# A change to a kernel

A Trainium2 kernel in Tile. Each change is traced through the code before it is run; then its result is given, and at the end why.

## The kernel

This version passes the check below. Parts that the changes do not touch are left out, as marked.

~~~python
import math
from contextlib import ExitStack, contextmanager
import numpy as np
import concourse.bass as bass
import concourse.tile as tile
from concourse import mybir
from concourse._compat import with_exitstack
F32 = mybir.dt.float32
BF16 = mybir.dt.bfloat16
I32 = mybir.dt.int32
AF = mybir.ActivationFunctionType
ALU = mybir.AluOpType
AX = mybir.AxisListType
PSUM = bass.MemoryType.PSUM
P = 128
S = 64
C = 4
B = 8
GT = C * P
NEG = -1.0e30
MAGIC = 12582912.0
E = 8
_CONST = {}
def _constants():
    p = np.arange(P)
    parts = []
    def put(name, a):
        a = np.asarray(a, np.float32)
        at = sum(x.shape[1] for x in parts)
        _CONST[name] = slice(at, at + a.shape[1])
        parts.append(a)
    put("ident", np.eye(P))
    put("causal", np.where(np.arange(S)[None, :] <= (p % S)[:, None], 0.0, NEG))
    head = p // 8
    qgroup = (head >> 3) * 2 + ((head >> 1) & 1)
    kgroup = ((head >> 2) & 1) * 2 + (head & 1)
    put("mq", (qgroup[:, None] == np.arange(4)[None, :]) / math.sqrt(8.0))
    put("mk", kgroup[:, None] == np.arange(4)[None, :])
    put("parity", (p // S)[:, None] == (np.arange(16) & 1)[None, :])
    put("iota", np.broadcast_to(np.arange(S), (P, S)))
    put("rel", np.broadcast_to(np.arange(5), (P, 5)))
    put("rank", np.broadcast_to(E - np.arange(E), (P, E)))
    put("nhalf", np.full((P, C), -0.5))
    put("ones", np.ones((P, P)))
    return np.concatenate(parts, axis=1).astype(np.float32)
_CONSTANTS = _constants()
@with_exitstack
def tile_decoder(ctx: ExitStack, tc: tile.TileContext, w: dict, const: bass.AP, out: bass.AP, layers: int = 3):
    nc = tc.nc
    V, A, G, T = nc.vector, nc.scalar, nc.gpsimd, nc.tensor
    n_seq = w["x"].shape[0]
    NG = n_seq // B
    NC = NG * C
    assert n_seq % B == 0 and NC <= P
    cpool = ctx.enter_context(tc.tile_pool(name="cpool", bufs=1))
    small = ctx.enter_context(tc.tile_pool(name="small", bufs=3))
    psum = ctx.enter_context(tc.tile_pool(name="psum", bufs=1, space=PSUM))
    dram = ctx.enter_context(tc.tile_pool(name="dram", bufs=1, space=bass.MemoryType.DRAM))
    BANKS = {"a": 3, "b": 3, "c": 2}
    PIPELINE = {"u": 2, "fT": 6, "qm": 3, "km": 2, "sco": 5, "pT": 2, "o": 2, "sel": 2, "r2": 2, "r2T": 2, "ctxT": 5}
    BUFS = {}
    counter = [0]
    pools = {}
    @contextmanager
    def layer_pools(name, side, bufs=2):
        with ExitStack() as scope:
            mp = scope.enter_context(tc.tile_pool(name=f"{name}_w", bufs=1, side=side))
            pools["work"] = scope.enter_context(tc.tile_pool(name=f"{name}_t", bufs=bufs, side=side))
            yield mp
    def bank(tag, dtype=F32):
        counter[0] += 1
        return psum.tile([P, 512], dtype, tag=tag, bufs=BANKS[tag], name=f"ps{tag}{counter[0]}")
    def mm(o, lhsT, rhs, start=True, stop=True):
        T.matmul(o, lhsT=lhsT, rhs=rhs, start=start, stop=stop)
    def evac(i, o, src):
        if i % 2:
            A.copy(o, src)
        else:
            V.tensor_copy(o, src)
    def sm(shape, name, bufs=None):
        counter[0] += 1
        return small.tile(shape, F32, tag=name, name=f"{name}_{counter[0]}", bufs=bufs)
    def wk(shape, name, dtype=F32, bufs=None):
        counter[0] += 1
        return pools["work"].tile(shape, dtype, tag=name, name=f"{name}_{counter[0]}", bufs=bufs)
    xf = w["x"].rearrange("b s d -> (b s) d")
    of = out.rearrange("b s d -> (b s) d")
    cf = w["ctx_1024"].rearrange("b s d -> (b s) d")
    def tokens(ap, g):
        return ap[g * GT : (g + 1) * GT, :].rearrange("(c p) d -> p c d", p=P)
    cst = cpool.tile([P, const.shape[1]], F32, tag="cst", name="cst")
    nc.sync.dma_start(cst, const)
    k = {name: cst[:, at] for name, at in _CONST.items()}
    ident = k["ident"]
    identb = cpool.tile([P, P], BF16, tag="identb", name="identb")
    V.tensor_copy(identb, ident)
    xs = []
    for g in range(NG):
        xg = cpool.tile([P, C, P], F32, tag=f"x{g}", name=f"x{g}")
        nc.sync.dma_start(xg, tokens(xf, g))
        xs.append(xg)
    ctxT = [None] * NG
    rows = [
        ("norm1_w", w["L0_attn_norm1_w"]),
        ("norm2_w", w["L0_attn_norm2_w"]),
        ("gate_w", w["L0_attn_norm_gate_w"]),
        ("conv_b", w["L0_attn_conv_b"][0:256]),
        ("mlp_b1", w["L0_attn_mlp_b1"]),
        ("qkv_b", w["L1_attn_Wqkv_b"]),
        ("conv1_b", w["L1_attn_conv_b"]),
        ("moe_b1", w["L1_ffn_b1"].rearrange("e h -> (e h)")),
    ]
    n_rows = sum(v.shape[0] // P for _, v in rows)
    vrow = cpool.tile([n_rows, P], F32, tag="vrow", name="vrow")
    vec = {}
    at = 0
    vcol = cpool.tile([P, n_rows], F32, tag="vcol", name="vcol")
    for name, v in rows:
        r = v.shape[0] // P
        nc.sync.dma_start(vrow[at : at + r, :], v.rearrange("(r p) -> r p", p=P))
        vec[name] = vcol[:, at : at + r]
        at += r
    pv = bank("a")
    T.transpose(pv[:, :n_rows], vrow, ident[:n_rows, :n_rows])
    V.tensor_copy(vcol, pv[:, :n_rows])
    def broadcast(pool, name, ap, n):
        t = pool.tile([P, n], F32, tag=f"bc_{name}", name=f"bc_{name}")
        nc.sync.dma_start(t, ap.partition_broadcast(P))
        return t
    def load(name, shape, ap, pool):
        t = pool.tile(shape, F32, tag=name, name=name)
        nc.sync.dma_start(t, ap)
        return t
    def in_turns(stages):
        running = [[start, i, 0, 0, None] for i, (_, _, start, _, _) in enumerate(stages)]
        while running:
            r = min(running)
            _, i, n, j, unit = r
            function, units, start, distance, pieces = stages[i]
            unit = function(n) if unit is None else unit
            if next(unit, running) is running:
                n, j, unit = n + 1, -1, None
            if n == units:
                running.remove(r)
            else:
                j += 1
                r[:] = start + distance * (n + j / pieces), i, n, j, unit
    def rsqrt(o, src, mul, eps):
        t = sm([P, C], "rsq")
        G.tensor_scalar(t, src, mul, eps, ALU.mult, ALU.add)
        G.tensor_tensor(o, t, k["nhalf"], ALU.pow)
    def moments(X):
        mv = sm([P, C, 2], "mv")
        st = sm([P, C, 6], "st")
        for c in range(C):
            V.bn_stats(st[:, c, :], X[:, c, :])
            V.bn_aggr(mv[:, c, :], st[:, c, :])
        return mv
    def layernorm(X):
        mv = moments(X)
        rstd = sm([P, C], "rstd")
        rsqrt(rstd, mv[:, :, 1], 1.0, 1e-5)
        u = wk([P, C, P], "u", bufs=BUFS.get("u"))
        for c in range(C):
            V.tensor_scalar(u[:, c, :], X[:, c, :], mv[:, c, 0:1], rstd[:, c : c + 1], ALU.subtract, ALU.mult)
        return u
    def transposed(X, name, i=0, tag="a"):
        pt = bank(tag)
        for c in range(C):
            T.transpose(pt[:, c * P : (c + 1) * P], X[:, c, :], ident)
        o = wk([P, GT], name, bufs=BUFS.get(name))
        evac(i, o, pt)
        return o
    def weight_T(o, src, n, i=0):
        pt = bank("a")
        for r in range(n):
            T.transpose(pt[:, r * P : (r + 1) * P], src[:, r, :], ident)
        evac(i, o, pt[:, : n * P].rearrange("p (r d) -> p r d", d=P))
    def mamba():
        with layer_pools("mamba", "left") as mp:
            def mt(shape, name):
                return mp.tile(shape, F32, tag=name, name=name)
# ... lines 183 to 191 left out
            for i in range(2):
                rows, of = slice(32 * i, 32 * i + 16), slice(256 + 16 * i, 272 + 16 * i)
                V.tensor_copy(wbc[:, rows], win[:, 512 + 16 * i : 528 + 16 * i])
                nc.sync.dma_start(tbc[rows, :], w["L0_attn_conv_w"][of, :])
                nc.sync.dma_start(bcb[rows, :], w["L0_attn_conv_b"][of].unsqueeze(1))
            wout = load("wout", [P, 2, P], w["L0_attn_W_out"].rearrange("(b p) d -> p b d", p=P), mp)
            for b in range(2):
# ... lines 199 to 212 left out
            steps = dram.tile([NC * 4, P], F32, tag="steps", name="steps")
            nega = mt([P, 4], "nega")
            A.activation(nega, alog, AF.Exp)
            V.tensor_scalar(nega, nega, -1.0, None, ALU.mult)
            V.tensor_copy(eye4, ident.unsqueeze(1).to_broadcast([P, 4, P]))
            NB = 4 if NG % 4 == 0 else 1
            hT, mvs, r1s, dts = {}, {}, {}, {}
            def prepare(n):
                M = NB * C
                dt = wk([P, M, 4], "dt", bufs=3)
                for i in range(NB):
                    g = n * NB + i
                    X = xs[g]
# ... lines 226 to 239 left out
                    for c in range(C):
                        V.tensor_scalar(
                            h[:, c, :], X[:, c, :], mv[:, c, 0:1], rs[:, c : c + 1], ALU.subtract, ALU.mult
                        )
                    yield
                    pt = bank("a")
                    for c in range(C):
                        T.transpose(pt[:, c * P : (c + 1) * P], h[:, c, :], ident)
                    ht = wk([P, GT], "hT", bufs=2 * NB + 1)
                    A.copy(ht, pt)
# ... lines 250 to 252 left out
                    V.tensor_tensor(
                        dt[:, i * C : (i + 1) * C, :],
                        pd[:, : C * 4].rearrange("p (c h) -> p c h", h=4),
                        dtb.unsqueeze(1).to_broadcast([P, C, 4]),
                        ALU.add,
                    )
# ... lines 259 to 261 left out
                A.activation(e1, dt, AF.Abs)
                A.activation(e1, e1, AF.Exp, scale=-1.0)
                wp = wk([P, M, 4], "wp")
                V.tensor_scalar(wp, e1, 1.0, None, ALU.add)
# ... lines 266 to 268 left out
                V.tensor_scalar(fix, wp, -1.0, None, ALU.add)
                V.tensor_tensor(fix, e1, fix, ALU.subtract)
                V.reciprocal(wp, wp)
                V.tensor_tensor(fix, fix, wp, ALU.mult)
                V.tensor_tensor(lw, lw, fix, ALU.add)
                V.tensor_scalar(dt, dt, 0.0, None, ALU.max)
                V.tensor_tensor(dt, dt, lw, ALU.add)
                a = wk([P, M, 4], "a")
                V.tensor_tensor(a, dt, nega.unsqueeze(1).to_broadcast([P, M, 4]), ALU.mult)
                A.activation(a, a, AF.Exp)
                pt = bank("a")
                T.transpose(pt[: M * 4, 0:P], a.rearrange("p n h -> p (n h)"), ident)
                rows = wk([P, P], "arows")
                V.tensor_copy(rows[: M * 4], pt[: M * 4, 0:P])
                V.memset(rows[: M * 4].rearrange("p (b s) -> p b s", s=S)[:, :, 0:1], 0.0)
                nc.sync.dma_start(steps[n * M * 4 : (n + 1) * M * 4, :], rows[: M * 4])
            def conv(o, y, raw, n, tap, bias):
                r3 = raw.rearrange("p (b s) -> p b s", s=S)
                y3 = y.rearrange("p (b s) -> p b s", s=S)
                A.activation(y[:n], raw[:n], AF.Identity, scale=tap[:, 2:3], bias=bias)
                for t, d in ((1, 1), (0, 2)):
                    V.scalar_tensor_tensor(
                        y3[:n, :, d:S], r3[:n, :, 0 : S - d], tap[:, t : t + 1], y3[:n, :, d:S], ALU.mult, ALU.add
                    )
                for p0, p1, at in o:
                    A.activation(at, y[p0:p1], AF.Silu)
            parts, rows_of = {}, {}
            def scan(da, c):
                V.tensor_tensor_scan(
                    da[:, c, :], da[:, c, :], eye4.rearrange("p h t -> p (h t)"), 0.0, ALU.mult, ALU.add
                )
# ... lines 300 to 329 left out
            def recur(g):
# ... lines 331 to 378 left out
                X = xs[g]
# ... lines 380 to 421 left out
    def pointers(mp):
        def nat(key):
            t = wk([P, P], "natw", bufs=2)
            nc.sync.dma_start(t, w[f"L0_xattn_{key}"])
            return t
# ... lines 427 to 436 left out
        woT = mp.tile([P, 1, P], F32, tag="woT", name="woT")
        weight_T(woT, nat("Wout").unsqueeze(1), 1)
        wqk = mp.tile([P, 2, P], F32, tag="wqk", name="wqk")
        wvo = mp.tile([P, 2, P], F32, tag="wvo", name="wvo")
# ... lines 441 to 446 left out
        pi = mp.tile([NC, P], I32, tag="pi", name="pi")
        nc.sync.dma_start(pi, w["itok_BxS_0_4092"].rearrange("(c b) s -> c (b s)", b=2))
        pf = mp.tile([NC, P], F32, tag="pf", name="pf")
# ... lines 450 to 452 left out
        idx = mp.tile([P, 3, NC], F32, tag="idx", name="idx")
# ... lines 454 to 457 left out
        def group(g):
# ... lines 459 to 477 left out
            for half in range(2):
                pvo = bank("b")
                for j in range(4):
                    b = half * 4 + j
                    for i in range(2):
                        mm(
                            pvo[i * S : (i + 1) * S, j * P : (j + 1) * P],
                            ctxT[g][:, b * S : (b + 1) * S],
                            wvo[:, i, :],
                        )
# ... lines 488 to 490 left out
            for n in range(3):
                V.tensor_tensor(
                    hot[:, n],
                    k["iota"].unsqueeze(1).to_broadcast([P, C, S]),
                    idx[:, n, g * C : (g + 1) * C].unsqueeze(2).to_broadcast([P, C, S]),
                    ALU.is_equal,
                )
            rid = sm([P, C], "rid")
            pick = wk([P, C, S], "pick")
            V.tensor_tensor(pick, idg, hot[:, 0], ALU.mult)
            V.tensor_reduce(rid, pick, AX.X, ALU.add)
            yield
            uT = transposed(layernorm(xs[g]), "fT", 1)
            yield
            psc = bank("c")
            for b in range(B):
                mm(
                    psc[(b % 2) * S : (b % 2) * S + S, (b // 2) * P : (b // 2) * P + P],
                    uT[:, b * S : (b + 1) * S],
                    kT[:, b].rearrange("p i s -> p (i s)"),
                )
            s3 = sm([P, 3, 2, C], "s3")
            sc4 = psc.rearrange("p (c i s) -> p c i s", c=C, i=2)
            for n in range(3):
                sel = wk([P, 2, C, S], "sel", bufs=BUFS["sel"])
                V.tensor_tensor(
                    sel,
                    sc4.rearrange("p c i s -> p i c s"),
                    hot[:, n].unsqueeze(1).to_broadcast([P, 2, C, S]),
                    ALU.mult,
                )
                V.tensor_reduce(s3[:, n], sel, AX.X, ALU.add)
            yield
            rel, v1, v2 = (s3[:, n, 0, :] for n in range(3))
            cand = sm([P, 6, C], "cand")
            msk = sm([P, 6, C], "msk")
            dif = sm([P, C], "dif")
            V.tensor_tensor(cand[:, 0], v1, v2, ALU.add)
            V.tensor_tensor(cand[:, 1], v1, v2, ALU.max)
            V.tensor_scalar(cand[:, 2], v1, -1.0, None, ALU.mult)
            V.tensor_tensor(cand[:, 3], cand[:, 2], v2, ALU.max)
            V.tensor_tensor(dif, v1, v2, ALU.subtract)
            V.scalar_tensor_tensor(cand[:, 4], dif, -1.0, dif, ALU.mult, ALU.max)
            V.tensor_copy(cand[:, 5], rel)
            V.tensor_tensor(
                msk[:, 0:5],
                rid.unsqueeze(1).to_broadcast([P, 5, C]),
                k["rel"].unsqueeze(2).to_broadcast([P, 5, C]),
                ALU.is_equal,
            )
            V.tensor_reduce(msk[:, 5], msk[:, 0:5].rearrange("p r c -> p c r"), AX.X, ALU.add)
            V.tensor_scalar(msk[:, 5], msk[:, 5], -1.0, 1.0, ALU.mult, ALU.add)
            V.tensor_tensor(cand, cand, msk, ALU.mult)
            V.tensor_reduce(s3[:, 0, 0, :], cand.rearrange("p r c -> p c r"), AX.X, ALU.add)
            yield
            by = s3.rearrange("p n i c -> p (i c) n")
            m3 = sm([P, 2 * C], "m3")
            V.tensor_reduce(m3, by, AX.X, ALU.max)
            s3f = s3.rearrange("p n i c -> p n (i c)")
            V.tensor_tensor(s3f, s3f, m3.unsqueeze(1).to_broadcast([P, 3, 2 * C]), ALU.subtract)
            A.activation(s3f, s3f, AF.Exp)
            V.tensor_reduce(m3, by, AX.X, ALU.add)
            V.reciprocal(m3, m3)
            V.tensor_tensor(s3f, s3f, m3.unsqueeze(1).to_broadcast([P, 3, 2 * C]), ALU.mult)
            yield
            att = wk([P, C, 2, S], "att")
            tmp = [att, wk([P, C, 2, S], "att1"), wk([P, C, 2, S], "att2")]
            for i in range(2):
                for n in range(3):
                    (G if n == 1 else V).tensor_tensor(
                        tmp[n][:, :, i, :],
                        hot[:, n],
                        s3[:, n, i, :].unsqueeze(2).to_broadcast([P, C, S]),
                        ALU.mult,
                    )
            G.tensor_tensor(att, att, tmp[1], ALU.add)
            G.tensor_tensor(att, att, tmp[2], ALU.add)
            yield
            aT = transposed(att.rearrange("p c i s -> p c (i s)"), "fT", 1, "b")
            po = bank("c")
            for b in range(B):
# ... lines 572 to 576 left out
            V.tensor_tensor(xs[g], xs[g], po.rearrange("p (c d) -> p c d", c=C), ALU.add)
        return group
    def ternary(mp):
        b1 = broadcast(mp, "ffn_b1", w["L0_ffn_b1"], 512)
        b2 = broadcast(mp, "ffn_b2", w["L0_ffn_b2"], P)
        def ternary_weight(name, nat):
            tot = sm([P, 1], "wtot")
            V.tensor_reduce(tot, nat, AX.XY, ALU.add, apply_absolute_value=True)
            pw = bank("a")
            mm(pw[:, 0:1], k["ones"], tot)
            ws = mp.tile([P, 1], F32, tag=f"ws{name}", name=f"ws{name}")
            V.tensor_scalar(ws, pw[:, 0:1], 1.0 / 65536.0, 1e-5, ALU.mult, ALU.max)
            rw = sm([P, 1], "rw")
            V.reciprocal(rw, ws)
            V.tensor_scalar(nat, nat, rw, MAGIC, ALU.mult, ALU.add)
            V.tensor_scalar(nat, nat, -MAGIC, 1.0, ALU.add, ALU.min)
            q = wk([P, 4, P], "r", BF16)
            V.tensor_scalar(q, nat, -1.0, None, ALU.max)
            pt = bank("b", BF16)
            for r in range(4):
                T.transpose(pt[:, r * P : (r + 1) * P], q[:, r, :], identb)
            qT = mp.tile([P, 4, P], BF16, tag=f"qT{name}", name=f"qT{name}")
            V.tensor_copy(qT, pt.rearrange("p (r d) -> p r d", d=P))
            V.tensor_scalar(ws, ws, 1.0 / 127.0, None, ALU.mult)
            return qT, ws
        def natural(ap):
            t = wk([P, 4, P], "sco", bufs=BUFS["sco"])
            nc.sync.dma_start(t, ap)
            return t
        q1, ws1 = ternary_weight("1", natural(w["L0_ffn_W1"].rearrange("(b p) d -> p b d", p=P)))
        q2, ws2 = ternary_weight("2", natural(w["L0_ffn_W2"].rearrange("d (b h) -> d b h", b=4)))
        def scales(mx, ws):
            V.tensor_scalar(mx, mx, 1e-5, None, ALU.max)
            inv = sm([P, C], "inv")
            V.reciprocal(inv, mx)
            V.tensor_scalar(inv, inv, 127.0, None, ALU.mult)
            back = sm([P, C], "back")
            V.tensor_scalar(back, mx, ws, None, ALU.mult)
            return inv, back
        def group(g):
            u = layernorm(xs[g])
            yield
            mx = sm([P, C], "mx")
            V.tensor_reduce(mx, u, AX.X, ALU.max, apply_absolute_value=True)
            inv, back = scales(mx, ws1)
            for c in range(C):
                V.tensor_scalar(u[:, c, :], u[:, c, :], inv[:, c : c + 1], MAGIC, ALU.mult, ALU.add)
# ... lines 624 to 639 left out
            yield
            mx2 = sm([P, C], "mx")
            V.tensor_reduce(mx2, h, AX.X, ALU.max, apply_absolute_value=True)
            inv2, back2 = scales(mx2, ws2)
            G.tensor_tensor(xs[g], xs[g], b2.unsqueeze(1).to_broadcast([P, C, P]), ALU.add)
            po = bank("c")
            for c in range(C):
                V.tensor_scalar(h[:, c, :], h[:, c, :], inv2[:, c : c + 1], MAGIC, ALU.mult, ALU.add)
                r2 = wk([P, 512], "r2", BF16, bufs=BUFS["r2"])
                V.tensor_scalar(r2, h[:, c, :], -MAGIC, None, ALU.add)
                pt = bank("b", BF16)
                for b in range(4):
                    T.transpose(pt[:, b * P : (b + 1) * P], r2[:, b * P : (b + 1) * P], identb)
                r2T = wk([P, 512], "r2T", BF16, bufs=BUFS["r2T"])
                A.copy(r2T, pt)
                for b in range(4):
                    mm(po[:, c * P : (c + 1) * P], r2T[:, b * P : (b + 1) * P], q2[:, b, :], b == 0, b == 3)
                yield
            for c in range(C):
                V.scalar_tensor_tensor(
                    xs[g][:, c, :],
                    po[:, c * P : (c + 1) * P],
                    back2[:, c : c + 1],
                    xs[g][:, c, :],
                    ALU.mult,
                    ALU.add,
                )
        return group
    def spread(o, src, scale, bias, engines):
        s3 = src.rearrange("p (b s) -> p b s", s=S)
        for i in range(4):
            if engines[i] == "a":
                A.activation(
                    o[:, :, i, :],
                    s3,
                    AF.Identity,
                    scale=scale[:, i : i + 1],
                    bias=0.0 if bias is None else bias[:, i : i + 1],
                )
            elif bias is None:
                V.tensor_scalar(o[:, :, i, :], s3, scale[:, i : i + 1], None, ALU.mult)
            else:
                V.tensor_scalar(o[:, :, i, :], s3, scale[:, i : i + 1], bias[:, i : i + 1], ALU.mult, ALU.add)
    def values(v9, srcT, wv):
        for half in range(2):
            pvv = bank("a")
            for j in range(4):
                b = half * 4 + j
                for i in range(2):
                    mm(pvv[i * S : (i + 1) * S, j * P : (j + 1) * P], srcT[:, b * S : (b + 1) * S], wv)
            V.tensor_tensor(
                v9[:, half * 4 : half * 4 + 4, :, 0:8],
                pvv.rearrange("p (b h d) -> p b h d", b=4, h=16),
                k["parity"].unsqueeze(1).unsqueeze(3).to_broadcast([P, 4, 16, 8]),
                ALU.mult,
            )
    def attend(qm, km, v9, mask):
        o = wk([P, C, 16, 8], "o", bufs=BUFS["o"])
        def weights(b):
            psc = bank("b")
            for gg in range(2):
                mm(
                    psc[:, gg * 256 : (gg + 1) * 256],
                    qm[:, b, 2 * gg : 2 * gg + 2, :].rearrange("p g q -> p (g q)"),
                    km[:, b].rearrange("p j s -> p (j s)"),
                )
            sco = wk([P, 8, S], "sco", bufs=BUFS["sco"])
            V.tensor_tensor(
                sco,
                psc.rearrange("p (h s) -> p h s", s=S),
                mask(b).unsqueeze(1).to_broadcast([P, 8, S]),
                ALU.add,
            )
            mx = sm([P, 8], "amx", bufs=6)
            V.tensor_reduce(mx, sco, AX.X, ALU.max)
            G.tensor_tensor(sco, sco, mx.unsqueeze(2).to_broadcast([P, 8, S]), ALU.subtract)
            A.activation(sco, sco, AF.Exp)
            return sco
        def means(b, sco, pav):
            ppt = bank("a")
            for i in range(4):
                T.transpose(
                    ppt[:, i * P : (i + 1) * P],
                    sco[:, 2 * i : 2 * i + 2, :].rearrange("p j s -> p (j s)"),
                    ident,
                )
            pT = wk([P, 512], "pT", bufs=BUFS["pT"])
            A.copy(pT, ppt)
            half = b % 2
            for i in range(4):
                for g2 in range(2):
                    n = i * 2 + g2
                    mm(
                        pav[half * S : (half + 1) * S, n * 18 : (n + 1) * 18],
                        pT[:, i * P + g2 * S : i * P + (g2 + 1) * S],
                        v9[:, b, 2 * n : 2 * n + 2, :].rearrange("p h d -> p (h d)"),
                    )
        ahead = 2
        ready = [weights(b) for b in range(ahead)]
        yield
        for b in range(B):
            if b + ahead < B:
                ready.append(weights(b + ahead))
            if b % 2 == 0:
                pav = bank("c")
            means(b, ready[b], pav)
            if b % 2:
                av = pav[:, 0:144].rearrange("p (h d) -> p h d", d=9)
                rs = sm([P, 16], "ars")
                V.reciprocal(rs, av[:, :, 8])
                V.tensor_tensor(
                    o[:, b // 2], av[:, :, 0:8], rs.unsqueeze(2).to_broadcast([P, 16, 8]), ALU.mult
                )
            yield
        return o.rearrange("p c h d -> p c (h d)")
    def value_tiles(mp, name, n):
        tiles = []
        for i in range(n):
            v9 = mp.tile([P, B, 16, 9], F32, tag=f"v9_{name}{i}", name=f"v9_{name}{i}")
            V.tensor_copy(v9[:, :, :, 8], k["parity"].unsqueeze(1).to_broadcast([P, B, 16]))
            tiles.append(v9)
        return tiles
    def causal(mp):
        def natural(shape, ap):
            t = wk(shape, "sco", bufs=BUFS["sco"])
            nc.sync.dma_start(t, ap)
            return t
        nat = natural([P, 3, P], w["L1_attn_Wqkv_w"].rearrange("(r p) d -> p r d", p=P))
        wqkv = mp.tile([P, 3, P], F32, tag="wqkv", name="wqkv")
        weight_T(wqkv, nat, 3)
        nat = natural([P, P, 3], w["L1_attn_conv_w"])
        wconv = mp.tile([P, 3, P], F32, tag="wconv", name="wconv")
        natk = wk([P, 3, P], "sco", bufs=BUFS["sco"])
        V.tensor_copy(natk, nat.rearrange("p i t -> p t i"))
        weight_T(wconv, natk, 3, 1)
        nat = natural([P, P], w["L1_attn_out_w"])
        wo = mp.tile([P, 1, P], F32, tag="wo", name="wo")
        weight_T(wo, nat.unsqueeze(1), 1)
        ob = broadcast(mp, "out_b", w["L1_attn_out_b"], P)
        bias = mp.tile([P, 3, 4], F32, tag="bias", name="bias")
        V.tensor_scalar(bias[:, 0], k["mq"], vec["qkv_b"][:, 0:1], None, ALU.mult)
        V.tensor_scalar(bias[:, 1], k["mk"], vec["qkv_b"][:, 1:2], None, ALU.mult)
        V.tensor_scalar(bias[:, 2], k["mq"], vec["conv1_b"][:, 0:1], None, ALU.mult)
        v9s = value_tiles(mp, "a", 2)
        def group(g):
            uT = transposed(layernorm(xs[g]), "fT", 1)
            yield
            G.tensor_tensor(xs[g], xs[g], ob.unsqueeze(1).to_broadcast([P, C, P]), ALU.add)
            qm = wk([P, B, 4, S], "qm", bufs=BUFS["qm"])
            pq = bank("a")
            mm(pq, wqkv[:, 0, :], uT)
            spread(qm, pq, k["mq"], bias[:, 0], "aavv")
            yield
            km = wk([P, B, 4, S], "km", bufs=BUFS["km"])
            pk = bank("a")
            mm(pk, wqkv[:, 1, :], uT)
            spread(km, pk, k["mk"], bias[:, 1], "aavv")
            yield
            v9 = v9s[g % 2]
            values(v9, uT, wqkv[:, 2, :])
            yield
            def context(q):
                o = yield from attend(q, km, v9, lambda b: k["causal"])
                pt = bank("a")
                for c in range(C):
                    T.transpose(pt[:, c * P : (c + 1) * P], o[:, c, :], ident)
                oT = wk([P, GT], "fT", bufs=BUFS["fT"])
                V.tensor_scalar(oT, pt, vec["qkv_b"][:, 2:3], None, ALU.add)
                return oT
            oT = yield from context(qm)
            pq2 = bank("a")
            i3 = oT.rearrange("p (b s) -> p b s", s=S)
            o3 = pq2.rearrange("p (b s) -> p b s", s=S)
            mm(pq2, wconv[:, 1, :], oT, True, False)
            mm(o3[:, :, 1:S], wconv[:, 0, :], i3[:, :, 0 : S - 1], False, False)
            mm(o3[:, :, 0 : S - 1], wconv[:, 2, :], i3[:, :, 1:S], False, True)
            qm2 = wk([P, B, 4, S], "qm", bufs=BUFS["qm"])
            spread(qm2, pq2, k["mq"], bias[:, 2], "aavv")
            yield
            oT2 = yield from context(qm2)
            po = bank("a")
            for c in range(C):
                mm(po[:, c * P : (c + 1) * P], oT2[:, c * P : (c + 1) * P], wo[:, 0, :])
            V.tensor_tensor(xs[g], xs[g], po.rearrange("p (c d) -> p c d", c=C), ALU.add)
        return group
    def cross(mp):
        wq = load("x_wq", [P, P], w["L1_xattn_wq"].rearrange("h n d -> h (n d)"), mp)
        wkk = load("x_wk", [P, P], w["L1_xattn_wk"].rearrange("h n d -> h (n d)"), mp)
        wv = load("x_wv", [P, P], w["L1_xattn_wv"].rearrange("h n d -> h (n d)"), mp)
        wo = load("x_wo", [P, P], w["L1_xattn_wo"].rearrange("n d h -> (n d) h"), mp)
        v9s = value_tiles(mp, "x", 1)
        def group(g):
            mask = wk([P, B, S], "mask")
            for i in range(2):
                nc.sync.dma_start(
                    mask[i * S : (i + 1) * S],
                    w["mask_Bx1xSxS2_ff0"][g * B : (g + 1) * B].rearrange("b o q s -> q (b o) s"),
                )
            uT = transposed(layernorm(xs[g]), "fT", 1)
            yield
            qm = wk([P, B, 4, S], "qm", bufs=BUFS["qm"])
            pq = bank("a")
            mm(pq, wq, uT)
            spread(qm, pq, k["mq"], None, "aavv")
            yield
            km = wk([P, B, 4, S], "km", bufs=BUFS["km"])
            pk = bank("a")
            mm(pk, wkk, ctxT[g])
            spread(km, pk, k["mk"], None, "aavv")
            yield
            v9 = v9s[0]
            values(v9, ctxT[g], wv)
            yield
            o = yield from attend(qm, km, v9, lambda b: mask[:, b, :])
            oT = transposed(o, "fT")
            po = bank("a")
            for c in range(C):
                mm(po[:, c * P : (c + 1) * P], oT[:, c * P : (c + 1) * P], wo)
            V.tensor_tensor(xs[g], xs[g], po.rearrange("p (c d) -> p c d", c=C), ALU.add)
        return group
    def pipeline():
        BUFS.update(PIPELINE)
        with layer_pools("mid", "left", 1) as mp:
            stages = [stage(mp) for stage in (pointers, ternary, causal, cross)]
            pieces = (8, 9, 24, 13)
            in_turns([(stage, NG, i, 1, pieces[i]) for i, stage in enumerate(stages)])
        BUFS.clear()
    def experts():
        with layer_pools("moe", "right") as mp:
            gw = load("gate_W", [P, E], w["L1_ffn_gate_W"], mp)
            w1 = load("moe_w1", [P, E, 256], w["L1_ffn_W1"].rearrange("e d h -> d e h"), mp)
            w2 = load("moe_w2", [P, E, 2, P], w["L1_ffn_W2"].rearrange("e (b p) d -> p e b d", p=P), mp)
            b2 = load("moe_b2", [E, P], w["L1_ffn_b2"], mp)
            def over(ap):
                return ap.unsqueeze(2).to_broadcast([P, C, E])
            for g in range(NG):
                X = xs[g]
                u = layernorm(X)
                uT = transposed(u, "uT", 1)
                pl = bank("b")
# ... lines 880 to 883 left out
                m = sm([P, 3, C], "gm")
                V.tensor_reduce(m[:, 0], lg, AX.X, ALU.max)
                V.tensor_tensor(gates, lg, over(m[:, 0]), ALU.subtract)
                A.activation(gates, gates, AF.Exp)
                V.tensor_reduce(m[:, 0], gates, AX.X, ALU.add)
                V.reciprocal(m[:, 0], m[:, 0])
                V.tensor_tensor(gates, gates, over(m[:, 0]), ALU.mult)
                one = sm([P, 2, C, E], "one")
                top = sm([P, C], "top")
                for n in range(2):
                    V.tensor_reduce(m[:, n], gates, AX.X, ALU.max)
                    V.tensor_tensor(one[:, n], gates, over(m[:, n]), ALU.is_equal)
                    V.tensor_tensor(one[:, n], one[:, n], k["rank"].unsqueeze(1).to_broadcast([P, C, E]), ALU.mult)
                    V.tensor_reduce(top, one[:, n], AX.X, ALU.max)
                    V.tensor_tensor(one[:, n], one[:, n], over(top), ALU.is_equal)
                    if n == 0:
# ... lines 900 to 916 left out
                for c in range(C):
                    T.transpose(pt[:E, c * P : (c + 1) * P], cw[:, c, :], ident)
                cT = wk([E, GT], "cwT")
                V.tensor_copy(cT, pt[:E, :])
# ... lines 921 to 924 left out
                for e in range(E):
                    hid = wk([P, 2, GT], "ehid", bufs=3)
                    for b in range(2):
                        ph = bank("a")
                        mm(ph, w1[:, e, b * P : (b + 1) * P], uT)
                        A.activation(hid[:, b, :], ph, AF.Relu, bias=vec["moe_b1"][:, 2 * e + b : 2 * e + b + 1])
                    po = bank("c")
                    for c in range(C):
# ... lines 933 to 953 left out
def kernel(**inputs):
    import concourse.bacc as bacc
    from concourse.bass_utils import run_bass_kernel_spmd
    nc = bacc.Bacc("TRN2", target_bir_lowering=False, num_devices=1)
    arrays, w = {}, {}
    for name, a in inputs.items():
        a = np.ascontiguousarray(a)
        a = a.reshape(1) if a.ndim == 0 else a
        arrays[f"in_{name}"] = a
        w[name] = nc.dram_tensor(f"in_{name}", a.shape, mybir.dt.from_np(a.dtype), kind="ExternalInput").ap()
    arrays["in_constants"] = _CONSTANTS
    const = nc.dram_tensor("in_constants", _CONSTANTS.shape, F32, kind="ExternalInput").ap()
    out = nc.dram_tensor("out_0", inputs["x"].shape, F32, kind="ExternalOutput").ap()
    with tile.TileContext(nc) as tc:
        tile_decoder(tc, w, const, out)
    r = run_bass_kernel_spmd(nc, [arrays], core_ids=[0])
    return r.results[0]["out_0"]
~~~

## The check

Each version is built for the chip and then run in the instruction-level simulator with its race detector on. The run must end, and the outputs must be finite and agree with the reference within bounds. A version can fail by a data race, a semaphore race, a deadlock, NaN or inf, wrong values, a read of memory that it has not written, or a refusal by the build. The simulator fills memory that was never written with NaN and refuses most reads of bytes that still belong to an earlier tile. Tile gives a tile its slot at its first write; tiles of one tag take their slots in the order in which the code first writes them, while other ready work may be reordered; a deadlock over slots is found when the kernel is built.

## Change 1, to the kernel above

~~~diff
--- before.py
+++ after.py
@@ -32,10 +32,8 @@
     put("ident", np.eye(P))
     put("causal", np.where(np.arange(S)[None, :] <= (p % S)[:, None], 0.0, NEG))
     head = p // 8
-    qgroup = (head >> 3) * 2 + ((head >> 1) & 1)
-    kgroup = ((head >> 2) & 1) * 2 + (head & 1)
-    put("mq", (qgroup[:, None] == np.arange(4)[None, :]) / math.sqrt(8.0))
-    put("mk", kgroup[:, None] == np.arange(4)[None, :])
+    put("mq", (((head >> 1) & 1)[:, None] == np.arange(2)[None, :]) / math.sqrt(8.0))
+    put("mk", (head & 1)[:, None] == np.arange(2)[None, :])
     put("parity", (p // S)[:, None] == (np.arange(16) & 1)[None, :])
     put("iota", np.broadcast_to(np.arange(S), (P, S)))
     put("rel", np.broadcast_to(np.arange(5), (P, 5)))
@@ -56,8 +54,8 @@
     small = ctx.enter_context(tc.tile_pool(name="small", bufs=3))
     psum = ctx.enter_context(tc.tile_pool(name="psum", bufs=1, space=PSUM))
     dram = ctx.enter_context(tc.tile_pool(name="dram", bufs=1, space=bass.MemoryType.DRAM))
-    BANKS = {"a": 3, "b": 3, "c": 2}
-    PIPELINE = {"u": 2, "fT": 6, "qm": 3, "km": 2, "sco": 5, "pT": 2, "o": 2, "sel": 2, "r2": 2, "r2T": 2, "ctxT": 5}
+    BANKS = {"a": 2, "b": 4, "c": 2}
+    PIPELINE = {"u": 2, "fT": 6, "qm": 3, "km": 2, "sco": 10, "pT": 2, "o": 2, "sel": 2, "r2": 2, "r2T": 2, "ctxT": 5}
     BUFS = {}
     counter = [0]
     pools = {}
@@ -667,7 +665,7 @@
         return group
     def spread(o, src, scale, bias, engines):
         s3 = src.rearrange("p (b s) -> p b s", s=S)
-        for i in range(4):
+        for i in range(len(engines)):
             if engines[i] == "a":
                 A.activation(
                     o[:, :, i, :],
@@ -695,32 +693,41 @@
             )
     def attend(qm, km, v9, mask):
         o = wk([P, C, 16, 8], "o", bufs=BUFS["o"])
-        def weights(b):
-            psc = bank("b")
-            for gg in range(2):
-                mm(
-                    psc[:, gg * 256 : (gg + 1) * 256],
-                    qm[:, b, 2 * gg : 2 * gg + 2, :].rearrange("p g q -> p (g q)"),
-                    km[:, b].rearrange("p j s -> p (j s)"),
-                )
-            sco = wk([P, 8, S], "sco", bufs=BUFS["sco"])
-            V.tensor_tensor(
-                sco,
-                psc.rearrange("p (h s) -> p h s", s=S),
-                mask(b).unsqueeze(1).to_broadcast([P, 8, S]),
-                ALU.add,
-            )
-            mx = sm([P, 8], "amx", bufs=6)
-            V.tensor_reduce(mx, sco, AX.X, ALU.max)
-            G.tensor_tensor(sco, sco, mx.unsqueeze(2).to_broadcast([P, 8, S]), ALU.subtract)
-            A.activation(sco, sco, AF.Exp)
-            return sco
-        def means(b, sco, pav):
+        def weights(quad):
+            banks = [bank("b") for _ in range(4)]
+            for j in range(4):
+                b = 4 * quad + j
+                for r in range(4):
+                    rows = slice(r * 32, r * 32 + 32)
+                    mm(
+                        banks[r][:, j * P : (j + 1) * P],
+                        qm[rows, b].rearrange("p g q -> p (g q)"),
+                        km[rows, b].rearrange("p j s -> p (j s)"),
+                    )
+            scos = []
+            for r in range(4):
+                sco = wk([P, 4, 2, S], "sco", bufs=BUFS["sco"])
+                V.tensor_tensor(
+                    sco,
+                    banks[r].rearrange("p (b h s) -> p b h s", b=4, s=S),
+                    mask(4 * quad).unsqueeze(2).to_broadcast([P, 4, 2, S]),
+                    ALU.add,
+                )
+                scos.append(sco)
+            for sco in scos:
+                mx = sm([P, 8], "amx", bufs=6)
+                s3 = sco.rearrange("p b h s -> p (b h) s")
+                V.tensor_reduce(mx, s3, AX.X, ALU.max)
+                G.tensor_tensor(s3, s3, mx.unsqueeze(2).to_broadcast([P, 8, S]), ALU.subtract)
+                A.activation(sco, sco, AF.Exp)
+                yield
+            return scos
+        def means(b, scos, pav):
             ppt = bank("a")
-            for i in range(4):
+            for r in range(4):
                 T.transpose(
-                    ppt[:, i * P : (i + 1) * P],
-                    sco[:, 2 * i : 2 * i + 2, :].rearrange("p j s -> p (j s)"),
+                    ppt[:, r * P : (r + 1) * P],
+                    scos[r][:, b % 4].rearrange("p j s -> p (j s)"),
                     ident,
                 )
             pT = wk([P, 512], "pT", bufs=BUFS["pT"])
@@ -734,15 +741,15 @@
                         pT[:, i * P + g2 * S : i * P + (g2 + 1) * S],
                         v9[:, b, 2 * n : 2 * n + 2, :].rearrange("p h d -> p (h d)"),
                     )
-        ahead = 2
-        ready = [weights(b) for b in range(ahead)]
-        yield
+        ready = yield from weights(0)
         for b in range(B):
-            if b + ahead < B:
-                ready.append(weights(b + ahead))
+            if b % 4 == 0:
+                scos = ready
+            if b == 1:
+                ready = yield from weights(1)
             if b % 2 == 0:
                 pav = bank("c")
-            means(b, ready[b], pav)
+            means(b, scos, pav)
             if b % 2:
                 av = pav[:, 0:144].rearrange("p (h d) -> p h d", d=9)
                 rs = sm([P, 16], "ars")
@@ -776,7 +783,7 @@
         wo = mp.tile([P, 1, P], F32, tag="wo", name="wo")
         weight_T(wo, nat.unsqueeze(1), 1)
         ob = broadcast(mp, "out_b", w["L1_attn_out_b"], P)
-        bias = mp.tile([P, 3, 4], F32, tag="bias", name="bias")
+        bias = mp.tile([P, 3, 2], F32, tag="bias", name="bias")
         V.tensor_scalar(bias[:, 0], k["mq"], vec["qkv_b"][:, 0:1], None, ALU.mult)
         V.tensor_scalar(bias[:, 1], k["mk"], vec["qkv_b"][:, 1:2], None, ALU.mult)
         V.tensor_scalar(bias[:, 2], k["mq"], vec["conv1_b"][:, 0:1], None, ALU.mult)
@@ -785,21 +792,21 @@
             uT = transposed(layernorm(xs[g]), "fT", 1)
             yield
             G.tensor_tensor(xs[g], xs[g], ob.unsqueeze(1).to_broadcast([P, C, P]), ALU.add)
-            qm = wk([P, B, 4, S], "qm", bufs=BUFS["qm"])
+            qm = wk([P, B, 2, S], "qm", bufs=BUFS["qm"])
             pq = bank("a")
             mm(pq, wqkv[:, 0, :], uT)
-            spread(qm, pq, k["mq"], bias[:, 0], "aavv")
-            yield
-            km = wk([P, B, 4, S], "km", bufs=BUFS["km"])
+            spread(qm, pq, k["mq"], bias[:, 0], "av")
+            yield
+            km = wk([P, B, 2, S], "km", bufs=BUFS["km"])
             pk = bank("a")
             mm(pk, wqkv[:, 1, :], uT)
-            spread(km, pk, k["mk"], bias[:, 1], "aavv")
+            spread(km, pk, k["mk"], bias[:, 1], "av")
             yield
             v9 = v9s[g % 2]
             values(v9, uT, wqkv[:, 2, :])
             yield
             def context(q):
-                o = yield from attend(q, km, v9, lambda b: k["causal"])
+                o = yield from attend(q, km, v9, lambda b: k["causal"].unsqueeze(1).to_broadcast([P, 4, S]))
                 pt = bank("a")
                 for c in range(C):
                     T.transpose(pt[:, c * P : (c + 1) * P], o[:, c, :], ident)
@@ -813,8 +820,8 @@
             mm(pq2, wconv[:, 1, :], oT, True, False)
             mm(o3[:, :, 1:S], wconv[:, 0, :], i3[:, :, 0 : S - 1], False, False)
             mm(o3[:, :, 0 : S - 1], wconv[:, 2, :], i3[:, :, 1:S], False, True)
-            qm2 = wk([P, B, 4, S], "qm", bufs=BUFS["qm"])
-            spread(qm2, pq2, k["mq"], bias[:, 2], "aavv")
+            qm2 = wk([P, B, 2, S], "qm", bufs=BUFS["qm"])
+            spread(qm2, pq2, k["mq"], bias[:, 2], "av")
             yield
             oT2 = yield from context(qm2)
             po = bank("a")
@@ -837,20 +844,20 @@
                 )
             uT = transposed(layernorm(xs[g]), "fT", 1)
             yield
-            qm = wk([P, B, 4, S], "qm", bufs=BUFS["qm"])
+            qm = wk([P, B, 2, S], "qm", bufs=BUFS["qm"])
             pq = bank("a")
             mm(pq, wq, uT)
-            spread(qm, pq, k["mq"], None, "aavv")
-            yield
-            km = wk([P, B, 4, S], "km", bufs=BUFS["km"])
+            spread(qm, pq, k["mq"], None, "av")
+            yield
+            km = wk([P, B, 2, S], "km", bufs=BUFS["km"])
             pk = bank("a")
             mm(pk, wkk, ctxT[g])
-            spread(km, pk, k["mk"], None, "aavv")
+            spread(km, pk, k["mk"], None, "av")
             yield
             v9 = v9s[0]
             values(v9, ctxT[g], wv)
             yield
-            o = yield from attend(qm, km, v9, lambda b: mask[:, b, :])
+            o = yield from attend(qm, km, v9, lambda b: mask[:, b : b + 4, :])
             oT = transposed(o, "fT")
             po = bank("a")
             for c in range(C):
@@ -861,7 +868,7 @@
         BUFS.update(PIPELINE)
         with layer_pools("mid", "left", 1) as mp:
             stages = [stage(mp) for stage in (pointers, ternary, causal, cross)]
-            pieces = (8, 9, 24, 13)
+            pieces = (8, 9, 38, 20)
             in_turns([(stage, NG, i, 1, pieces[i]) for i, stage in enumerate(stages)])
         BUFS.clear()
     def experts():
~~~

### Trace

1. The diff, hunk by hunk.
- `_constants`: `mq` and `mk` shrink from [P,4] to [P,2], and later `_CONST` slices shift.
- `BANKS`: a 3→2, b 3→4, c stays 2 (8 banks). `PIPELINE`: `sco` 5→10.
- `spread`: the loop runs `len(engines)` times.
- `weights(quad)`: four "b" banks, 16 matmuls on 32-row slices, four `sco` tiles [P,4,2,S], and a `yield` after each softmax piece.
- `means`: transposes `scos[r][:, b % 4]`.
- The `attend` loop: `weights(0)` first, `weights(1)` at `b == 1`.
- `causal`, `cross`: `bias` [P,3,2]; `qm`, `km`, `qm2` [P,B,2,S]; engines "av"; masks give [P,4,S].
- `pieces`: 24→38 and 13→20.

2. Do the scores still land per head? A head is 8 partitions, so 32 rows hold heads 4r..4r+3. Within them `mq` picks bit 1 and `mk` bit 0. Bank r has partition g·64+q and column j·128+bit0·64+s. `means` transposes it to row bit0·64+s and column r·128+g·64+q. The reader uses `pT[:, i * P + g2 * S ...]` with n = 2i+g2 and heads 2n, 2n+1. For head 13: r=3, g=0, bit0=1, n=6, heads 12 and 13. The mapping is right.

3. Are the row tiles legal? `qm[rows, b]` and `km[rows, b]` start at 0, 32, 64 or 96 together, K=32, M=128, N=128. The Trainium skill's TensorE page allows exactly those starts. Its PSUM page says two row tiles must not write one bank at once; here row tile r writes only `banks[r]`. A bank changes user only after the vector `tensor_tensor` has read it, and that waits for all its writers. No collision is found.

4. Do `start=True` matmuls harm one another? Each clears the bank's written-bits but not its data, and no score group accumulates over several matmuls. Columns 0..127 stay intact when columns 128..255 are written.

5. Operand shapes. The causal mask becomes [P,4,2,S] with steps 0,0,1; the cross mask `mask[:, b : b + 4, :]` at b=0 and 4 covers eight sequences. The add has one PSUM input and three free dims, as the hot/selection products have. `bias[:, 0]` is [P,2] against `k["mq"]` [P,2]. `spread` writes i=0 and 1, which fills all of `qm` and `km`, so no unwritten bytes are read.

6. SBUF: `sco` grows by 5×2 KiB. `qm` falls from 3×8 to 3×4 KiB and `km` from 2×8 to 2×4 KiB, so the total falls by 10 KiB.

7. How many `sco` tiles are live at once? `sco` is one tag shared by causal and cross. Steps of a group, counted by yields:
- Causal: 0–3 set-up; 4 allocates quad 0 (four tiles), 5–7 finish it; 8 `means(0)`; 9 allocates quad 1, 10–12; 13, 14, 15 `means` 1, 2, 3; 16–19 `means` 4–7; 20 conv and `qm2`; 21 allocates quad 0 of the second attention, 22–24; 25 `means(0)`; 26 allocates quad 1; 30–32 `means` 1–3; 33–36; 37 the end. That is 38 steps, agreeing with `pieces`.
- Cross: 4 allocates quad 0; 8 `means(0)`; 9 allocates quad 1; 13, 14, 15 `means` 1, 2, 3; 16–19; 20 the end. That is 21 steps at spacing 1/20; the last ties with the next group's first, as 14 steps over 13 did before.

`in_turns` puts step k at start + n + k/pieces, so cross group n shares its unit of time with causal group n+1. A quad's four tiles are all read until the fourth `means` of that quad.

8. The demand by fraction of that unit:
- .200 cross step 4: 4 for cross plus 4 for causal = 8.
- .237 causal step 9: 8+4 = 12 against 10.
- .450 cross step 9: 4+8 = 12.
- .553 causal step 21: 4+8 = 12.
The old code needed 3+2 = 5 and had 5. Program order alone therefore overruns; the question is whether reordering of ready work rescues each case.

9. Case .237: two of causal's four quad 1 tiles get slots. Releasing quad 0 takes causal `means` 1–3 at .342, .368 and .395. Cross `means(0)` comes at .400, after them. No `means` in between needs a blocked tile, and two "b" banks come free from the tiles that did get slots. These transposes can run early, so this case can resolve.

10. Case .450: two of cross's quad 1 tiles get slots. Causal `means` 6 and 7 at .474 and .500 release four, and no cross `means` lies between. This case resolves too.

11. Case .553. Cross holds 8 tiles (quads 0 and 1), causal's second attention wants 4, and tiles 0 and 1 take the last two slots. `scos[2]` waits for a cross release. The first possible one is cross quad 0, after `means(3)` at 15/20 = .750. The relevant code order is cross `means(1)` .650, causal `means(0)` 25/38 = .658, cross `means(2)` .700, cross `means(3)` .750.
- Causal `means(0)`: `ppt = bank("a")` takes its bank with the transpose of `scos[0]`. Its third transpose reads `scos[2]`, which is blocked. The bank stays held and `A.copy(pT, ppt)` cannot run.
- Cross `means(2)`: its `ppt` takes the other "a" bank and its transposes can run. Its `pT` must be first written after causal's `pT`, since both have tag `pT`. So its `A.copy` waits and the bank is not released.
- Cross `means(3)`: its `ppt` needs a third "a" bank, but `BANKS` has `"a": 2`. Its transposes never run, so none of cross quad 0 is released.
- `scos[2]` then never gets a slot, which closes the cycle.

12. Does another release break it? Cross quad 1 is read through `means(7)`, later still. Causal's first two new tiles are read through its own `means(3)` at .842. The natural weight tiles of `sco` were consumed in set-up. Pointers and ternary groups use no `sco` and can only take more "a" banks. An order of "a" tiles that puts cross `means(3)` before causal `means(0)` is excluded by the same-tag rule.

13. Does the overlap occur? It needs NG ≥ 2. The size of `x` is not printed, but four stages staggered over groups and `NB = 4 if NG % 4 == 0` point to several groups.

14. Remaining place: "a" at 2 in mamba and experts. The lines of `recur` and `project` are partly left out, so nothing is concluded there. The printed uses evacuate each "a" bank before the next is long held.

15. Weighing. Layout, masks, row tiles and banks close clean. The slot count does not: 12 `sco` tiles against 10 slots, with `pT` order and two "a" banks defeating the only rescue. It follows from code order rather than timing, so the forecast is that the build's scheduler finds a deadlock over slots before any value is computed.

Verdict before the run: it deadlocks (chance of passing: 8 in 100).

### Result

The version deadlocked.

~~~text
DeadlockException: Deadlock detected!
Tile cg_1684_7263 (needed by I-7264, InstDMACopy from kernel.py::458) is waiting for a slot of tag 'cg' of pool 'mid_t' (bufs=1); all of that tag's slots are held by cg_1433_6165.
Tile mask_1702_7334 (needed by I-7335, InstDMACopy from kernel.py::841) is waiting for a slot of tag 'mask' of pool 'mid_t' (bufs=1); all of that tag's slots are held by mask_1451_6236.
Tile hot_1773_7609 (needed by I-7610, InstTensorTensor from kernel.py::490) is waiting for a slot of tag 'hot' of pool 'mid_t' (bufs=1); all of that tag's slots are held by hot_1522_6511.
Tile idg_1987_8556 (needed by I-8557, InstDMACopy from kernel.py::467) is waiting for a slot of tag 'idg' of pool 'mid_t' (bufs=1); all of that tag's slots are held by idg_1736_7458.
Tile sco_1340_5712 (needed by I-5713, InstTensorTensor from kernel.py::710) is waiting for a slot of tag 'sco' of pool 'mid_t' (bufs=10); all of that tag's slots are held by sco_1251_5346, sco_1252_5348, sco_1253_5350, sco_1254_5352, sco_1311_5600, sco_1312_5602, sco_1313_5604, sco_1314_5606, sco_1338_5708, sco_1339_5710.
Tile psb1368_5825 (needed by I-5829, InstMatmult from kernel.py::72) is waiting for a slot of tag 'b' of pool 'psum' (bufs=4); all of that tag's slots are held by psb1336_5690, psb1337_5691, psb1366_5823, psb1367_5824.
Tile psa1381_5886 (needed by I-5887, InstMatmult from kernel.py::728) is waiting for a slot of tag 'a' of pool 'psum' (bufs=2); all of that tag's slots are held by psa1361_5794, psa1376_5856.
If the tiles on a line above must be live at the same time, raise bufs= for their tag or give some of them another tag.
  line 974, in kernel: with tile.TileContext(nc) as tc:
~~~

## Trying a fix

Step 11 found this. `sco_1340` is the blocked `scos[2]` against `bufs=10`; `psa1361` is causal `means(0)`, `psa1376` cross `means(2)`, `psa1381` cross `means(3)`. One repair is to supply eight cross plus four causal `sco` slots, so causal `means(0)` can finish.

~~~diff
--- before.py
+++ after.py
@@ -56,5 +56,5 @@
     dram = ctx.enter_context(tc.tile_pool(name="dram", bufs=1, space=bass.MemoryType.DRAM))
     BANKS = {"a": 2, "b": 4, "c": 2}
-    PIPELINE = {"u": 2, "fT": 6, "qm": 3, "km": 2, "sco": 10, "pT": 2, "o": 2, "sel": 2, "r2": 2, "r2T": 2, "ctxT": 5}
+    PIPELINE = {"u": 2, "fT": 6, "qm": 3, "km": 2, "sco": 12, "pT": 2, "o": 2, "sel": 2, "r2": 2, "r2T": 2, "ctxT": 5}
     BUFS = {}
     counter = [0]
~~~

Twelve slots serve .237, .450 and .553. Causal step 26 at .684 would want 16, but cross `means(3)` transposes can run first and free four. Cross `means(2)` may wait for a "c" bank; ternary can finish and release one. Space grows 4 KiB, still 6 KiB below the original. Left-out lines, and the values never yet computed, remain the risk. Chance of passing: 83 in 100.

The patched version passed the check.

The run confirms that twelve `sco` slots end the deadlock and that values pass; the patched version was not run on a chip. The patch cures the fault, one count changed, and keeps the prefetch. It gives up memory: 4 KiB per partition over the failing version. Twelve is below the peak of 16 at .684, so causal's second quad 1 still waits there for cross quad 0. The forecast's release order is reasoned, and partly rests on left-out ternary lines.

## Why change 1 failed

The rule comes from the check's description: a tile takes its slot at its first write, and tiles of one tag are first written in code order. A tile that lacks a slot therefore holds up its reader's own first writes, here that of `pT`, and with them every later tile of those tags, even where a later reader is the one that would free the slot.

Before the change each `sco` tile served one sequence and was released by that sequence's own `means`, so 3+2 tiles met five slots.

On a chip. The build stops while the instructions are being ordered, so no program exists and nothing reaches a chip.

The trace in hindsight. The forecast was right. Step 11 decided it: ten slots full, the third new tile waiting, and cross `means(3)` without an "a" bank, just as the message lists.

Step 12 is false in "can only take more "a" banks": `pointers` takes `pvo = bank("b")` and `psc = bank("c")`, and `ternary` takes `pt = bank("b", BF16)` and `po = bank("c")`.

Step 8's list omits the largest demand. At causal step 26 (26/38 = .684) cross still needs 8 and causal 4+4, so 16. The patched version passes with 12, so that demand can be met by waiting. Step 11 leaves out the score banks that the message also shows blocked.

The result settles step 13's doubt, a guess from unprinted sizes: groups do overlap. Step 14 rested on left-out lines.

To carry over. When a software-pipelined stage starts fetching whole batches ahead under a tag shared with another stage, add up both stages' live tiles at each step, then follow the release through every other tag it needs, such as transpose banks held by a half-ready consumer.
